# A change to a kernel

A Trainium2 kernel in raw Bass for eight cores. Each change is traced through the code before it is run; then its result is given, and at the end why.

## The inputs

From the reference program:

~~~python
kernel_name = 'mk_adaln_d1_jaxref_1024_43c8be'
def setup_inputs(seed: int = 0):
    np.random.seed(seed)
    _w = jnp.asarray
    def _L0_attn_setup():
        import jax, jax.numpy as jnp
        import numpy as np
        D_MODEL, N_HEADS, N_KV, HEAD_DIM, D_LAT = (1024, 8, 2, 128, 32)
        N_REP = N_HEADS // N_KV
        B, T = (2, 2048)
        key = jax.random.key(seed)
        ks = jax.random.split(key, 8)
        s = lambda fan_in: 1.0 / np.sqrt(fan_in)
        return {'x': jax.random.normal(ks[0], (B, T, D_MODEL), jnp.float32), 'wq': jax.random.normal(ks[1], (D_MODEL, N_HEADS * HEAD_DIM), jnp.float32) * s(D_MODEL), 'wk_down': jax.random.normal(ks[2], (D_MODEL, N_KV * D_LAT), jnp.float32) * s(D_MODEL), 'wv_down': jax.random.normal(ks[3], (D_MODEL, N_KV * D_LAT), jnp.float32) * s(D_MODEL), 'wk_up': jax.random.normal(ks[4], (D_LAT, HEAD_DIM), jnp.float32) * s(D_LAT), 'wv_up': jax.random.normal(ks[5], (D_LAT, HEAD_DIM), jnp.float32) * s(D_LAT), 'wo': jax.random.normal(ks[6], (N_HEADS * HEAD_DIM, D_MODEL), jnp.float32) * s(N_HEADS * HEAD_DIM)}
    _L0_attn_in = _L0_attn_setup()
    def _L0_ffn_setup():
        import jax, jax.numpy as jnp
        import numpy as np
        TOP_K = 2
        key = jax.random.key(seed)
        ks = jax.random.split(key, 8)
        B, T, D, H, E = (2, 2048, 1024, 512, 8)
        s = 1.0 / np.sqrt(D)
        return {'x': jax.random.normal(ks[0], (B, T, D), dtype=jnp.float32), 'W_g': jax.random.normal(ks[1], (D, E), dtype=jnp.float32) * s, 'W_gate': jax.random.normal(ks[2], (E, D, H), dtype=jnp.float32) * s, 'W_up': jax.random.normal(ks[3], (E, D, H), dtype=jnp.float32) * s, 'W_down': jax.random.normal(ks[4], (E, H, D), dtype=jnp.float32) * (1.0 / np.sqrt(H)), 'W_shared_gate': jax.random.normal(ks[5], (D, H), dtype=jnp.float32) * s, 'W_shared_up': jax.random.normal(ks[6], (D, H), dtype=jnp.float32) * s, 'W_shared_down': jax.random.normal(ks[7], (H, D), dtype=jnp.float32) * (1.0 / np.sqrt(H))}
    _L0_ffn_in = _L0_ffn_setup()
    _L0_c = _w((lambda *s: np.random.randn(*s).astype(np.float32) * 0.05)(8, 1024))
    _L0_wmod = _w((lambda *s: np.random.randn(*s).astype(np.float32) * 0.05)(1024, 6 * 1024) * (1024 ** -0.5))
    _d = {
        "L0_attn_x": _L0_attn_in["x"],
        "L0_attn_wq": _L0_attn_in["wq"],
        "L0_attn_wk_down": _L0_attn_in["wk_down"],
        "L0_attn_wv_down": _L0_attn_in["wv_down"],
        "L0_attn_wk_up": _L0_attn_in["wk_up"],
        "L0_attn_wv_up": _L0_attn_in["wv_up"],
        "L0_attn_wo": _L0_attn_in["wo"],
        "L0_ffn_W_g": _L0_ffn_in["W_g"],
        "L0_ffn_W_gate": _L0_ffn_in["W_gate"],
        "L0_ffn_W_up": _L0_ffn_in["W_up"],
        "L0_ffn_W_down": _L0_ffn_in["W_down"],
        "L0_ffn_W_shared_gate": _L0_ffn_in["W_shared_gate"],
        "L0_ffn_W_shared_up": _L0_ffn_in["W_shared_up"],
        "L0_ffn_W_shared_down": _L0_ffn_in["W_shared_down"],
        "L0_c": _L0_c,
        "L0_wmod": _L0_wmod,
    }
    _x0 = _d["L0_attn_x"]
    _d["L0_attn_x"] = jax.random.normal(jax.random.fold_in(jax.random.key(seed), 1), (8, 2048, 1024), dtype=_x0.dtype)
    del _x0
    return _d
~~~

## The kernel

This version passes the check below. Parts that the changes do not touch are left out, as marked.

~~~python
import numpy as np
import ml_dtypes
from contextlib import ExitStack
import concourse.bass as bass
import concourse.mybir as mybir
from concourse.bass_utils import run_bass_kernel_spmd
F32 = mybir.dt.float32
BF16 = mybir.dt.bfloat16
AX = mybir.AxisListType.X
ALU = mybir.AluOpType
ACT = mybir.ActivationFunctionType
T = 2048
D = 1024
NQT = T // 128
NDC = D // 128
LAT = 32
E = 8
# ... lines 18 to 24 left out
NT = T // 128
NR = 39
NV = 6
NX = 4
UNITS = [(c, p, j) for c in range(4) for p in range(4) for j in range(4 * c + 4)]
UNO = {u: n for n, u in enumerate(UNITS)}
NU = len(UNITS)
def units_to(c):
    return sum(4 * (4 * b + 4) for b in range(c))
# ... lines 34 to 40 left out
def held(region):
    s = region // 6
    return (E if s == 0 else s - 1), region % 6
# ... lines 44 to 48 left out
def prep_project(c):
    s = [("pj", c, 4, k) for k in range(4)] + [("k2", c)]
    s += [("pj", c, 0, k) for k in range(4)] + [("pj", c, 1, k) for k in range(4)] + [("kn", c)]
    s += [("pj", c, 2, k) for k in range(4)] + [("pj", c, 3, k) for k in range(4)] + [("q2", c)]
# ... lines 53 to 59 stand in the diff
    for step in range(2 * len(tiles) + 5):
        for n, i in enumerate(tiles):
            k = step - 2 * n
            if 0 <= k < 5:
                s += post(i)[k]
    return s
# ... lines 66 to 73 left out
def weave(main, extra):
    s, k = [], 0
    for n, x in enumerate(main):
        s.append(x)
        is_open = x[0] == "pj" and x[3] < 3
        while k < len(extra) * (n + 1) // len(main) and not (is_open and extra[k][0] in ("mr", "wo")):
            s.append(extra[k])
            k += 1
    return s + extra[k:]
def with_weights(s, w):
# ... lines 84 to 90 stand in the diff
        s.append(("u", u))
# ... lines 92 to 110 left out
def merge_early(units, first, n, second):
    heads = []
    for x in units:
        if x[0] == "u":
            heads.append([x])
        else:
# ... lines 117 to 140 stand in the diff
    if t + 1 < NT + NR:
# ... lines 142 to 146 left out
def schedule():
# ... lines 148 to 150 left out
    for dc in range(NDC + 1):
# ... lines 152 to 157 left out
    rows = [[("mr", m, 0), ("mr", m, 1)] for m in range(6)]
# ... lines 159 to 167 left out
    f = weave(prep_turn(3) + prep_project(3), sums[5] + rows[5])
# ... lines 169 to 205 stand in the diff
        if (t - NT) % 2:
# ... lines 207 to 210 left out
def banks(sched):
    rings = ((0, 1, 2, 3, 4, 5, 6, 7), (6, 7), (2, 3))
    phase, n, at = 0, 0, {}
# ... lines 214 to 225 left out
def build_program():
# ... lines 227 to 237 left out
    dwdown = nc.dram_tensor("w_down", [E, HE, D], F32, kind="ExternalInput")
# ... lines 239 to 243 left out
    d_h2 = nc.dram_tensor("h2_rows", [T, D], BF16, kind="Internal")
    dy = nc.dram_tensor("y", [T + 128, D], F32, kind="ExternalOutput")
# ... lines 246 to 265 left out
    with ctx:
        def sb(name, shape, dt):
            return nc.alloc_sbuf_tensor(name, shape, dt)
        def sem(name):
            return ctx.enter_context(nc.semaphore(name))
        base, _top = nc.bump_sbuf(220800)
        def at(name, shape, dt, off):
            return nc.alloc_sbuf_tensor_at(name, shape, dt, offset=base + off)
# ... lines 274 to 280 left out
        def every_fourth(rows, dc):
            o = 512 * (dc // 4)
            return rows[:, o:o + 512].rearrange("p (a u) -> p u a", u=4)[:, dc % 4, :]
# ... lines 284 to 290 stand in the diff
        q_aug = high("q_aug", [128, 2, 2 * D], BF16, 0)
# ... lines 292 to 297 left out
        xTr = [high("xTr%d" % k, [128, NDC, 128], BF16, 4, 2048 * k) for k in range(2)]
# ... lines 299 to 309 left out
        ca_col = high("ca_col", [128, 8], F32, 9, 4032)
# ... lines 311 to 317 stand in the diff
        rsg = high("rsg", [128, 512], F32, 12, 2048)
# ... lines 319 to 322 left out
        xw = [high("xw%d" % k, [128, D], F32, 18 + k) for k in range(NX)]
# ... lines 324 to 326 left out
        wg_bf = high("wg_bf", [128, NDC, 8], BF16, 23, 2560)
# ... lines 328 to 335 stand in the diff
        r_v = high("r_v", [128, NT, E], F32, 23, 1536)
        r_slot = high("r_slot", [128, NT, E], F32, 23, 1536)
# ... lines 338 to 340 left out
        identb = at("identb", [128, 128], BF16, 198656)
        iota = at("iota", [128, 128], BF16, 198912)
        tri = at("tri", [128, 128], BF16, 199168)
        onesb = at("onesb", [128, 128], BF16, 199424)
        lane_c = at("lane_c", [128, 6], F32, 199680)
# ... lines 346 to 349 left out
        xg = at("xg", [128, 2, D], BF16, 200448)
# ... lines 351 to 354 left out
        yb = at("yb", [128, 2, D], F32, 212736)
        r_m = high("r_m", [128, NT], F32, 8, 0)
        r_n = high("r_n", [128, NT], F32, 8, 64)
        r_w = high("r_w", [128, 2, NT], F32, 8, 128)
        r_res = high("r_res", [128, 2, NT], F32, 8, 256)
        r_hi = high("r_hi", [128, 3, 2 * NT], BF16, 8, 384)
        r_cnt = high("r_cnt", [128, 4, E], F32, 8, 576)
# ... lines 362 to 364 left out
        r_rf = high("r_rf", [128, 2 * NT], F32, 8, 1088)
        r_tf = high("r_tf", [128, 2 * NT], F32, 8, 1216)
# ... lines 367 to 370 left out
        r_pad = high("r_pad", [128, NR], F32, 8, 3008)
# ... lines 372 to 379 stand in the diff
        rr = at("rr", [128, 512], F32, 210688)
        sp = [ctx.enter_context(nc.psum_tensor("sp%d" % i, [128, 2, 512], F32)) for i in range(2)]
        ps = [sp[i // 2][:, i % 2, :] for i in range(4)]
        ps += [ctx.enter_context(nc.psum_tensor("ps%d" % i, [128, 512], F32))[:, :] for i in range(4, 8)]
        psb = [p.bitcast(BF16) for p in ps]
        d_const, d_id, d_c = sem("d_const"), sem("d_id"), sem("d_c")
        d_x = [sem("d_x%d" % k) for k in range(NXR)]
        d_mod = [sem("d_mod%d" % k) for k in range(8)]
        d_wup, d_kd, d_kv = sem("d_wup"), sem("d_kd"), sem("d_kv")
        d_wq = [sem("d_wq%d" % k) for k in range(8)]
# ... lines 390 to 392 left out
        d_x1 = [sem("d_x1%d" % k) for k in range(NX)]
        d_h2w = [sem("d_h2w%d" % k) for k in range(2)]
        d_hg = [sem("d_hg%d" % k) for k in range(4)]
        d_yl = [sem("d_yl%d" % k) for k in range(4)]
        d_y = [sem("d_y%d" % k) for k in range(4)]
# ... lines 398 to 405 left out
        p_s, p_pv, p_out = sem("p_s"), sem("p_pv"), sem("p_out")
        p_xr, p_rt, p_rank, p_map = sem("p_xr"), sem("p_rt"), sem("p_rank"), sem("p_map")
        p_xt, p_g, p_u, p_at, p_dn = sem("p_xt"), sem("p_g"), sem("p_u"), sem("p_at"), sem("p_dn")
        v_self, v_init = sem("v_self"), sem("v_init")
        p_row, v_row = sem("p_row"), sem("v_row")
        v_macc, v_mod, v_wup, v_wo = sem("v_macc"), sem("v_mod"), sem("v_wup"), sem("v_wo")
        v_st, v_hT, v_proj = sem("v_st"), sem("v_hT"), sem("v_proj")
        v_k2, v_knm, v_q2, v_kvb = sem("v_k2"), sem("v_knm"), sem("v_q2"), sem("v_kvb")
# ... lines 414 to 428 stand in the diff
            c, o = lo // 512, 512 * (dc % 4) + lo % 512
# ... lines 430 to 437 left out
        with nc.Block() as block:
            @block.sync
            def _(sync):
# ... lines 441 to 460 left out
                def load_x(i):
                    if i == 0:
                        sync.wait_ge(p_wo, 4)
                    if i >= NX:
                        sync.wait_ge(d_x1[i % NX], 16 * (i // NX))
# ... lines 466 to 500 stand in the diff
                        load_mod(n)
# ... lines 502 to 517 left out
                for dch in range(2):
                    sync.wait_ge(d_sc[dch], 16 * NR)
            @block.gpsimd
            def _(gpsimd):
                gpsimd.dma_start(out=wk_in[:], in_=dwkd.ap().rearrange("(p k) n -> p k n", k=8)).then_inc(d_kd, 16)
                gpsimd.dma_start(out=wv_bf[:], in_=dwvd.ap().rearrange("(p k) n -> p k n", k=8)).then_inc(d_kv, 16)
# ... lines 524 to 530 stand in the diff
                def factors(c):
# ... lines 532 to 551 left out
                def fetch(region, e, q):
# ... lines 553 to 556 left out
                    else:
                        side = 2
                        rows = dwdown[e].rearrange("(c p) n -> p c n", p=128)[:, 2 * (q % 2):2 * (q % 2) + 2, :]
                        dst = w_region(region).rearrange("p (c n) -> p c n", c=2)
                    done = d_ws if e == E else d_w7 if e == 7 else d_wm[side]
                    gpsimd.dma_start(out=dst, in_=rows).then_inc(done, 16)
# ... lines 563 to 571 stand in the diff
                            gpsimd.wait_ge(*n1_done(k))
# ... lines 573 to 591 stand in the diff
                        gpsimd.wait_ge(v_tab, 1)
                    elif k in (12, 13):
                        gpsimd.wait_ge(g_wsd, 8)
                        gpsimd.wait_ge(v_row, 8)
                    elif k == 15:
                        gpsimd.wait_ge(p_wup, 1)
                    elif k == 16:
# ... lines 599 to 609 stand in the diff
# ... lines 610 to 612 left out
# ... lines 613 to 625 stand in the diff
                        gpsimd.wait_ge(v_tab, 1)
                        for k in range(2):
                            gpsimd.wait_ge(d_h2w[k], 16 * (NT // 2))
                    gpsimd.wait_ge(p_xt, t - 1)
# ... lines 630 to 632 left out
                dy_half = dy.ap().rearrange("t (h c) -> (t h) c", h=2)
# ... lines 634 to 641 stand in the diff
# ... lines 642 to 646 left out
# ... lines 647 to 653 stand in the diff
# ... lines 654 to 658 left out
                    elif kind == "n1":
# ... lines 660 to 667 stand in the diff
                        add_routed(n)
            @block.tensor
            def _(pe):
                freed = {}
                def claim(b):
                    if b in freed:
                        pe.wait_ge(*freed.pop(b))
# ... lines 675 to 683 left out
                def wq_transpose(dc):
                    pe.wait_ge(d_wq[dc], 16)
                    b = XB[("wqt", dc)]
# ... lines 687 to 693 stand in the diff
# ... lines 694 to 829 left out
                def router_transpose(i):
                    pe.wait_ge(v_h2, i + 1)
                    b = XB[("xr", i)]
                    claim(b)
                    for dc in range(NDC):
# ... lines 835 to 843 stand in the diff
                        t = pe.matmul(ps[b][:, 0:8], xTr[i % 2][:, dc, :], wg_bf[:, dc, :],
                                      start=(dc == 0), stop=(dc == NDC - 1))
                    t.then_inc(p_rt, 1)
                    freed[b] = (v_lg, i + 1)
                def rank():
                    pe.wait_ge(v_top, 1)
                    claim(3)
                    cols = r_sx[:].rearrange("p a b -> p (a b)")
                    end = E * (NT + 1)
                    pe.matmul(ps[3][:, 0:end], onesb[:], cols[:, 0:end], start=True, stop=False)
                    for n in range(2, NT + 1):
                        pe.matmul(ps[3][:, E * n:end], onesb[:], cols[:, E:E + end - E * n],
# ... lines 856 to 878 stand in the diff
                    claim(4)
                    for dc in range(NDC):
                        m = pe.transpose(psb[4][:, 128 * dc:128 * (dc + 1)], every_fourth(rows, dc), identb[:])
                    m.then_inc(p_xt, 1)
# ... lines 883 to 952 left out
                for item in SCHED:
# ... lines 954 to 984 left out
                    elif kind == "rt":
# ... lines 986 to 993 stand in the diff
# ... lines 994 to 1001 left out
            def _(vec):
                done = [0]
                def then(inst):
                    done[0] += 1
                    inst.then_inc(v_self, 1)
                    vec.wait_ge(v_self, done[0])
# ... lines 1008 to 1151 left out
                def router_copy(i):
                    vec.wait_ge(p_xr, i + 1)
                    if i == 0:
                        vec.wait_ge(p_proj, 24)
                    if i >= 2:
                        vec.wait_ge(p_rt, i - 1)
                    vec.tensor_copy(xTr[i % 2][:].rearrange("p a b -> p (a b)"), psb[XB[("xr", i)]]).then_inc(v_xr, 1)
                def logits(i):
                    vec.wait_ge(p_rt, i + 1)
                    vec.tensor_copy(lg[:, i, :], ps[XB[("rt", i)]][:, 0:8]).then_inc(v_lg, 1)
                def per_tile(v):
                    return v[:, :, None].to_broadcast([128, NT, E])
                def top_sub():
                    vec.wait_ge(v_lg, NT)
                    vec.wait_ge(v_h2, NT)
# ... lines 1167 to 1200 stand in the diff
                                           iota[:, None, 0:16].to_broadcast([128, E, 16]), ALU.is_gt))
                    then(vec.reduce_sum(tiles, r_gt[:], axis=AX))
                    then(vec.tensor_tensor(r_lt[:], iota[:, None, 0:E].to_broadcast([128, E, E]),
                                           iota[:, 0:E, None].to_broadcast([128, E, E]), ALU.is_lt))
# ... lines 1205 to 1213 stand in the diff
                    then(vec.tensor_copy(r_si[:], r_sl[:]))
                    then(vec.tensor_scalar(r_ri[:], r_si[:], 127, None, ALU.bitwise_and))
# ... lines 1216 to 1239 stand in the diff
                    then(vec.tensor_scalar(r_pad[:], r_mp[:, 2, :], lane_c[:, 2:3], lane_c[:, 1:2],
# ... lines 1241 to 1255 left out
                def gated(t):
# ... lines 1257 to 1260 left out
                    vec.tensor_tensor(act_s[:], ps[1][:, :], silu_s[:], ALU.mult).then_inc(v_act, 1)
# ... lines 1262 to 1278 stand in the diff
                                                     gbv[:, cols], ALU.mult, ALU.mult).then_inc(v_y, 1)
# ... lines 1280 to 1288 left out
                for item in SCHED:
# ... lines 1290 to 1316 left out
                    elif kind == "stat":
# ... lines 1318 to 1333 stand in the diff
                        gated(n)
# ... lines 1335 to 1337 left out
            def _(act):
# ... lines 1339 to 1408 left out
                def factors(c, p):
                    n = 4 * c + p
                    act.wait_ge(p_pv, UNO[(c, p, 4 * c + 3)] + 1)
# ... lines 1412 to 1415 left out
                    act.activation(rr[64:128, :], rl[64:128, :], ACT.Exp, scale=-1.0).then_inc(a_rd, 1)
# ... lines 1417 to 1430 stand in the diff
                    act.wait_ge(p_at, t + 1)
                    if t >= 2:
                        act.wait_ge(p_dn, 2 * (t - 1))
                    act.copy(actT[:, t % 2, :, :].rearrange("p a b -> p (a b)"), psb[5][:, 0:512]).then_inc(a_aT, 1)
# ... lines 1435 to 1441 left out
                for item in SCHED:
# ... lines 1443 to 1455 left out
                    elif kind == "u":
# ... lines 1457 to 1466 stand in the diff
                        x_copy(n)
# ... lines 1468 to 1503 left out
~~~

## The check

Each version is built for the chip and then run in the instruction-level simulator with its race detector on. The run must end, and the outputs must be finite and agree with the reference within bounds. A version can fail by a data race, a semaphore race, a deadlock, NaN or inf, wrong values, a read of memory that it has not written, or a refusal by the build. The simulator fills memory that was never written with NaN and refuses most reads of bytes that still belong to an earlier tile.

## Change 1, to the kernel above

~~~diff
--- before.py
+++ after.py
@@ -53,7 +53,7 @@
     s += [("pj", c, 5, k) for k in range(4)] + [("qn", c)]
     return s
 def post(i):
-    ahead = [("ldx", i + 2)] if i + 2 < NT else []
+    ahead = [("ldx", i + 2)] if i + 2 < 14 else []
     return [ahead + [("out", i, 0), ("out", i, 1)], [("stat", i)], [("n", i)], [("xr", i)], [("rt", i)]]
 def post_run(tiles):
     s = []
@@ -84,7 +84,7 @@
     return spread(s, w) if w else s
 LOW, UPP = 0, 24
 def loads(pages, half):
-    return [("w", half + k) for k in pages if held(half + k) not in ((E, 4), (E, 5))]
+    return [("w", half, k) for k in pages if half or held(k) not in ((E, 4), (E, 5))]
 def attention(c):
     s = []
     for u in range(units_to(c), units_to(c + 1)):
@@ -117,24 +117,40 @@
             heads[-1].append(x)
     cut = sum(len(h) for h in heads[:n])
     return merge(units[:cut], first) + merge(units[cut:], second)
-SLOT = {t: t % 4 if t < 12 else t % 2 for t in range(NT)}
-EARLIER = {t: [b for b in range(t) if SLOT[b] == SLOT[t]] for t in range(NT)}
-USES = [sum(SLOT[t] == k for t in range(NT)) for k in range(4)]
-def shared_tile(t):
+ORDER = (0, 1, 2, 12, 3, 13, 4, 14, 5, 15, 6, 7, 8, 9, 10, 11)
+KEPT = 12
+H_AT = [((2, 3, 0, 1)[t % 4] if t < 8 else t % 2) for t in range(NT)]
+H_PREV = [[b for b in range(t) if H_AT[b] == H_AT[t]] for t in range(NT)]
+LOADED = [t for t in range(NT) if ORDER[t] < KEPT]
+Y_AT = dict(zip(LOADED, (0, 1, 2, 0, 1, 2, 0, 1, 2, 0, 1, 0)))
+Y_PREV = {t: [b for b in LOADED if b < t and Y_AT[b] == Y_AT[t]] for t in LOADED}
+Y_USES = [sum(Y_AT[t] == k for t in LOADED) for k in range(3)]
+PLACE = {2: 10, 10: 2, 8: 11, 11: 8}
+def shared_tile(t, rest, sort):
     s = [("g", t)]
     if t:
         s.append(("at", t - 1))
+    if t < 4:
+        s += [("out", 12 + t, 0), ("out", 12 + t, 1), ("stat", 12 + t)]
     s.append(("u2", t))
+    if t < 4:
+        s.append(("n", 12 + t))
+    s += sort[:1]
     if t + 1 < NT:
         s.append(("xt", t + 1))
+    if 1 <= t < 5:
+        s.append(("xr", 11 + t))
+    s += sort[1:2]
     if t:
         s.append(("dn", t - 1))
+    if 1 <= t < 5:
+        s.append(("rt", 11 + t))
+    s += sort[2:] + rest
     if t + 3 < NT:
         s.append(("lh", t + 3))
-    if 2 < t + 2 < 14:
-        s.append(("ly", t + 2))
-    if t in (13, 14):
-        s.append(("ly", t + 1))
+    for b in LOADED[2:]:
+        if t == max([b - 2] + [e + 1 for e in Y_PREV[b]]):
+            s.append(("ly", b))
     return s
 def routed_tile(t):
     s = [("g", t), ("at", t - 1), ("u2", t)]
@@ -169,37 +185,24 @@
     f = with_weights(f, loads((12, 13, 14, 15), LOW) + loads((20, 21), LOW))
     f += [("ldx", 0), ("ldx", 1)] + with_weights(post_run(range(0, 3)), loads((22, 23), LOW) + loads((6, 14), UPP))
     s += merge(attention(2), f)
-    f = with_weights(post_run(range(3, 12)), loads(range(8), LOW) + loads((0,), UPP))
+    f = with_weights(post_run(range(3, 12)), loads(range(8), LOW))
     w = [("lws", 0), ("lws", 1)]
     for n in range(8):
         w += [("wsd", n)] + ([("lws", n + 2)] if n < 6 else [])
-    f = weave(f, w) + loads((12, 13), UPP)
+    f = weave(f, w) + loads((12, 13), UPP) + [("ldx", 14), ("ldx", 15)]
+    f += [("lh", 0), ("lh", 1), ("ly", 0), ("ly", 1)]
     s += merge(attention(3), f)
-    s += [("pv", NU - 2), ("pv", NU - 1), ("nz", 3, 3), ("tail", 0)]
-    s += [("lh", 0), ("lh", 1), ("lh", 2), ("ly", 0), ("ly", 1), ("ly", 2)]
-    rest = {n: [] for n in range(-1, NT)}
-    for n, i in enumerate(range(12, 16)):
-        for k in range(5):
-            rest[n - 1 + (k + 1) // 2 if k else n - 1] += post(i)[k]
-    s += rest[-1]
-    s.append(("xt", 0))
-    early = loads((20, 21, 22, 4, 5), UPP)
-    late = loads((7, 9, 10, 11, 18, 19, 8, 23, 1, 2, 3), UPP)
+    s += [("pv", NU - 2), ("pv", NU - 1), ("nz", 3, 3), ("tail", 0), ("xt", 0)]
+    s += [("lh", 2)] + loads((9, 1, 3), UPP)
+    rest = {3: loads((7, 10, 11), UPP), 5: loads((0, 18), UPP), 6: loads((19,), UPP), 8: loads((20,), UPP),
+            11: loads((21,), UPP), 13: [("s_f", 0)] + loads((4, 5, 22), UPP)}
+    sort = {4: [("none", 0), ("none", 0), ("s_a", 0)], 5: [("s_b", 0)], 6: [("s_b", 1)],
+            7: [("s_d", 0), ("s_c", 0), ("s_d", 1)], 8: [("s_d", 2)],
+            9: [("hot", 0)], 10: [("hot", 1), ("map", 0)], 11: [("hot", 2), ("map", 1)], 12: [("hot", 3), ("map", 2)],
+            13: [("none", 0), ("map", 3)]}
     for t in range(NT):
-        s += shared_tile(t)
-        s += rest[t]
-        if t == 4:
-            s += [("s_a", 0), ("s_b", 0)] + early
-        if t == 5:
-            s += [("s_c", 0), ("s_d", 0)]
-        if t == 7:
-            s.append(("s_e", 0))
-        if t == 8:
-            s.append(("s_f", 0))
-        if t >= 8:
-            s += late[:2]
-            del late[:2]
-    s += [("gat", NT), ("gat", NT + 1), ("xt", NT), ("gat", NT + 2)]
+        s += shared_tile(t, rest.get(t, []), sort.get(t, []))
+    s += [("gat", NT), ("gat", NT + 1)] + loads((8, 23, 2), UPP) + [("xt", NT), ("gat", NT + 2)]
     last = [("w7", q) for q in range(6)]
     for t in range(NT, NT + NR):
         s += routed_tile(t)
@@ -284,7 +287,7 @@
         def low(name, shape, dt, page, off=0):
             return at(name, shape, dt, 4096 * (LOW + page) + off)
         def high(name, shape, dt, page, off=0):
-            return at(name, shape, dt, 4096 * (UPP + page) + off)
+            return at(name, shape, dt, 4096 * (UPP + PLACE.get(page, page)) + off)
         wm = low("wm", [128, 8, D], F32, 0)
         xr = low("xr", [128, NXR, D], F32, 8)
         hT = low("hT", [128, 8, 2 * D], BF16, 16)
@@ -311,7 +314,7 @@
         knm = high("knm", [8, 2, 4], F32, 9, 4064)
         wqT = high("wqT", [128, 2, 8, 128], BF16, 10)
         wo_pk = high("wo_pk", [128, 2, D], BF16, 10)
-        wq_in = high("wq_in", [128, 4, 2 * D], BF16, 11)
+        wq_in = [high("wq_in%d" % k, [128, 2 * D], BF16, 11 + k) for k in range(4)]
         q2 = high("q2", [128, 4, 512], BF16, 11)
         lnt = high("lnt", [128, D], F32, 11)
         wsd_in = [high("wsd_in%d" % k, [128, 512], F32, 12 + k) for k in range(2)]
@@ -328,8 +331,8 @@
         st_bn = high("st_bn", [128, 2, 2, 6], F32, 23, 2688)
         st_mv = high("st_mv", [128, NT, 2], F32, 23, 2784)
         st_l = high("st_l", [128, NQT, 4], F32, 23, 3040)
-        r_map = [high("r_map%d" % k, [128, 8, NV, NR], BF16, pg) for k, pg in enumerate((7, 9, 10, 11))]
-        r_col = [high("r_col%d" % k, [128, NT, 128], BF16, 18 + k) for k in range(2)]
+        r_map = [high("r_map%d" % k, [128, 8, NV, NR], BF16, 4 + k) for k in range(2)]
+        r_col = [high("r_col%d" % k, [128, 8, 128], BF16, 22, 2048 * k) for k in range(2)]
         r_p = high("r_p", [128, NT, E], F32, 23)
         r_s1 = high("r_s1", [128, NT, E], F32, 23, 512)
         r_s2 = high("r_s2", [128, NT, E], F32, 23, 1024)
@@ -372,8 +375,8 @@
         r_ex = high("r_ex", [128, 3, NR], F32, 8, 3168)
         nb = at("nb", [128, 4, D], BF16, 212736)
         pT = at("pT", [128, 4, 2, 512], BF16, 200448)
-        h_rows = [xg[:, 0, :], xg[:, 1, :]] + [high("h_rows%d" % k, [128, D], BF16, 1, 2048 * (k - 2))[:, :] for k in (2, 3)]
-        y_rows = [yb[:, 0, :], yb[:, 1, :]] + [high("y_rows%d" % k, [128, D], F32, k)[:, :] for k in (2, 3)]
+        h_rows = [xg[:, 0, :], xg[:, 1, :]] + [high("h_rows%d" % k, [128, D], BF16, 0, 2048 * (k - 2))[:, :] for k in (2, 3)]
+        y_rows = [yb[:, 0, :], yb[:, 1, :], high("y_rows2", [128, D], F32, 2)[:, :]]
         nln = at("nln", [8, 512], F32, 208640)
         bbf = at("bbf", [8, 512], BF16, 210688)
         rl = at("rl", [128, 512], F32, 208640)
@@ -414,15 +417,20 @@
         v_z, v_x1, v_xr, v_h2 = sem("v_z"), sem("v_x1"), sem("v_xr"), sem("v_h2")
         v_mv, v_ln, v_lg = sem("v_mv"), sem("v_ln"), sem("v_lg")
         v_sub, v_top, v_hot, v_tab = sem("v_sub"), sem("v_top"), sem("v_hot"), sem("v_tab")
+        v_slot, v_col = sem("v_slot"), sem("v_col")
         v_act, v_y = sem("v_act"), sem("v_y")
         a_c, a_n1, a_hT = sem("a_c"), sem("a_n1"), sem("a_hT")
         a_wqT, a_wq, a_proj, a_bd = sem("a_wqT"), sem("a_wq"), sem("a_proj"), sem("a_bd")
         a_exp, a_ln, a_rd, a_rexp, a_silu = sem("a_exp"), sem("a_ln"), sem("a_rd"), sem("a_rexp"), sem("a_silu")
-        a_xt, a_aT, a_hot = sem("a_xt"), sem("a_aT"), sem("a_hot")
+        a_xt, a_aT, a_hot, a_xr = sem("a_xt"), sem("a_aT"), sem("a_hot"), sem("a_xr")
         g_rs1, g_rstd, g_n1 = sem("g_rs1"), sem("g_rstd"), sem("g_n1")
         g_wsd, g_part = sem("g_wsd"), sem("g_part")
         SCHED = schedule()
         XB = banks(SCHED)
+        def y_place(t):
+            return xw[ORDER[t] % NX][:, :] if ORDER[t] >= KEPT else y_rows[Y_AT[t]]
+        def xr_done(i):
+            return (v_xr, i + 1) if i < KEPT else (a_xr, i - KEPT + 1)
         def n1_done(i):
             return (a_n1, i + 1) if i < 4 else (g_n1, i - 3)
         def hT_at(dc, lo, w):
@@ -466,35 +474,38 @@
                         sync.wait_ge(v_ln, i - NX + 1)
                     sync.dma_start(out=xw[i % NX][:], in_=dx[128 * i:128 * (i + 1), :]).then_inc(d_xw[i % NX], 16)
                 def store_x1(i):
+                    if i >= KEPT:
+                        return
                     sync.wait_ge(v_x1, 2 * (i + 1))
                     sync.dma_start(out=dy[128 * i:128 * (i + 1), :], in_=xw[i % NX][:]).then_inc(d_x1[i % NX], 16)
                 def store_h2(i):
                     sync.wait_ge(v_h2, i + 1)
                     sync.dma_start(out=d_h2[128 * i:128 * (i + 1), :], in_=h2o[:, i % 2, :]).then_inc(d_h2w[i % 2], 16)
                 def load_h2(t):
-                    k = SLOT[t]
-                    if EARLIER[t]:
-                        sync.wait_ge(p_xt, EARLIER[t][-1] + 1)
+                    k, i = H_AT[t], ORDER[t]
+                    if H_PREV[t]:
+                        sync.wait_ge(p_xt, H_PREV[t][-1] + 1)
                     elif k < 2:
                         sync.wait_ge(p_pv, NU)
                     else:
-                        sync.wait_ge(p_s, NU)
-                    sync.wait_ge(d_h2w[t % 2], 16 * (t // 2 + 1))
-                    sync.dma_start(out=h_rows[k], in_=d_h2[128 * t:128 * (t + 1), :]).then_inc(d_hg[k], 16)
+                        sync.wait_ge(p_s, units_to(3))
+                    sync.wait_ge(d_h2w[i % 2], 16 * (i // 2 + 1))
+                    sync.dma_start(out=h_rows[k], in_=d_h2[128 * i:128 * (i + 1), :]).then_inc(d_hg[k], 16)
                 def load_y(t):
-                    k = SLOT[t]
-                    if EARLIER[t]:
-                        sync.wait_ge(d_y[k], 16 * len(EARLIER[t]))
+                    k, i = Y_AT[t], ORDER[t]
+                    if Y_PREV[t]:
+                        sync.wait_ge(d_y[k], 16 * len(Y_PREV[t]))
                     elif k < 2:
                         sync.wait_ge(p_tr, 16)
                     else:
                         sync.wait_ge(p_pv, NU)
-                    sync.wait_ge(d_x1[t % NX], 16 * (t // NX + 1))
-                    sync.dma_start(out=y_rows[k], in_=dy[128 * t:128 * (t + 1), :]).then_inc(d_yl[k], 16)
+                    sync.wait_ge(d_x1[i % NX], 16 * (i // NX + 1))
+                    sync.dma_start(out=y_rows[k], in_=dy[128 * i:128 * (i + 1), :]).then_inc(d_yl[k], 16)
                 def store_y(t):
-                    k = SLOT[t]
+                    i = ORDER[t]
                     sync.wait_ge(v_y, 2 * (t + 1))
-                    sync.dma_start(out=dy[128 * t:128 * (t + 1), :], in_=y_rows[k]).then_inc(d_y[k], 16)
+                    sync.dma_start(out=dy[128 * i:128 * (i + 1), :], in_=y_place(t)
+                                   ).then_inc(d_x1[i % NX] if i >= KEPT else d_y[Y_AT[t]], 16)
                 for item in SCHED:
                     kind, n = item[0], item[1]
                     if kind == "ml":
@@ -524,7 +535,7 @@
                 gpsimd.dma_start(out=wg_bf[:].rearrange("p (h u) n -> p h u n", h=2), in_=dwg.ap().rearrange("(h p u) n -> p h u n", h=2, u=4)).then_inc(d_kv, 16)
                 wq_k = dwq.ap().rearrange("(p k) n -> k p n", k=8)
                 for dc in range(NDC):
-                    gpsimd.dma_start(out=wq_in[:, dc // 2, D * (dc % 2):D * (dc % 2 + 1)], in_=wq_k[dc]).then_inc(d_wq[dc], 16)
+                    gpsimd.dma_start(out=wq_in[dc // 2][:, D * (dc % 2):D * (dc % 2 + 1)], in_=wq_k[dc]).then_inc(d_wq[dc], 16)
                 def load_wo(h):
                     gpsimd.dma_start(out=wo_in[:, h // 2, D * (h % 2):D * (h % 2 + 1)],
                                      in_=dwo[128 * h:128 * (h + 1), :]).then_inc(d_wo[h // 4], 16)
@@ -563,9 +574,9 @@
                 def weights_last(q):
                     gpsimd.wait_ge(p_dn, 2 * NT)
                     fetch(q, 7, q)
-                def weights(region):
-                    k = region % 24
-                    if region < UPP:
+                def weights(half, k):
+                    region = UPP + PLACE.get(k, k) if half else k
+                    if half == LOW:
                         if k < 8:
                             gpsimd.wait_ge(v_macc, 48)
                         elif k < 16:
@@ -573,19 +584,19 @@
                         else:
                             gpsimd.wait_ge(p_proj, 6 * ((k - 16) // 2 + 1))
                     elif k == 0:
-                        gpsimd.wait_ge(p_s, units_to(3))
-                    elif k == 1:
-                        gpsimd.wait_ge(p_xt, 12)
-                    elif k in (2, 3):
-                        gpsimd.wait_ge(d_y[k], 16 * USES[k])
-                    elif k in (7, 9, 10, 11, 18, 19):
-                        gpsimd.wait_ge(p_map, 1)
-                    elif k == 4:
-                        gpsimd.wait_ge(p_rt, NT)
-                    elif k == 5:
-                        gpsimd.wait_ge(p_xr, NT)
-                        for b in range(2):
-                            gpsimd.wait_ge(d_h2w[b], 16 * (NT // 2))
+                        gpsimd.wait_ge(p_xt, 6)
+                    elif k in (1, 9):
+                        gpsimd.wait_ge(p_s, NU)
+                    elif k == 2:
+                        gpsimd.wait_ge(d_y[k], 16 * Y_USES[k])
+                    elif k == 3:
+                        gpsimd.wait_ge(p_pv, NU)
+                    elif k in (4, 5, 22):
+                        gpsimd.wait_ge(p_map, 4)
+                    elif k in (7, 10):
+                        gpsimd.wait_ge(p_out, 2 * NT)
+                    elif k == 11:
+                        gpsimd.wait_ge(v_h2, NT)
                     elif k in (6, 14):
                         gpsimd.wait_ge(p_row, 8)
                     elif k in (8, 23):
@@ -599,11 +610,8 @@
                         gpsimd.wait_ge(v_kvb, 1)
                     elif k == 17:
                         gpsimd.wait_ge(p_mod, 2)
-                    elif k in (20, 21):
+                    elif k in (18, 19, 20, 21):
                         gpsimd.wait_ge(d_x1[k - 18], 16 * (NT // NX))
-                        gpsimd.wait_ge(v_ln, NT)
-                    elif k == 22:
-                        gpsimd.wait_ge(v_ln, NT)
                     fetch(region, *held(region))
                 def scale_wsd(n):
                     if n == 0:
@@ -613,13 +621,12 @@
                     cols = slice(512 * (n % 2), 512 * (n % 2 + 1))
                     gpsimd.tensor_tensor(w_of(16 + n, E), wsd_in[n % 2][:], gbv[:, cols],
                                          ALU.mult).then_inc(g_wsd, 1)
-                def weight_parts():
-                    gpsimd.wait_ge(v_hot, 1)
-                    for q in range(4):
-                        hot = r_map[q][:, :, 2, :]
-                        for k in range(3):
-                            part = r_hi[:, k, 8 * q:8 * q + 8, None].to_broadcast([128, 8, NR])
-                            gpsimd.tensor_tensor(r_map[q][:, :, 3 + k, :], hot, part, ALU.mult).then_inc(g_part, 1)
+                def weight_parts(q):
+                    gpsimd.wait_ge(v_hot, q + 1)
+                    hot = r_map[q % 2][:, :, 2, :]
+                    for k in range(3):
+                        part = r_hi[:, k, 8 * q:8 * q + 8, None].to_broadcast([128, 8, NR])
+                        gpsimd.tensor_tensor(r_map[q % 2][:, :, 3 + k, :], hot, part, ALU.mult).then_inc(g_part, 1)
                 def gather(t):
                     r = t - NT
                     if r == 0:
@@ -634,8 +641,10 @@
                 def add_routed(t):
                     r = t - NT
                     if r == 0:
-                        for x in range(4):
-                            gpsimd.wait_ge(d_y[x], 16 * USES[x])
+                        for x in range(3):
+                            gpsimd.wait_ge(d_y[x], 16 * Y_USES[x])
+                        for x in range(NX):
+                            gpsimd.wait_ge(d_x1[x], 16 * (NT // NX))
                     for dch in range(2):
                         cols = slice(512 * dch, 512 * (dch + 1))
                         gpsimd.wait_ge(v_y, 2 * t + dch + 1)
@@ -647,7 +656,7 @@
                 for item in SCHED:
                     kind, n = item[0], item[1]
                     if kind == "w":
-                        weights(n)
+                        weights(n, item[2])
                     elif kind == "w7":
                         weights_last(n)
                     elif kind == "lwo":
@@ -660,8 +669,8 @@
                         normalise1(n)
                     elif kind == "stat":
                         rstd(n)
-                    elif kind == "s_d":
-                        weight_parts()
+                    elif kind == "hot":
+                        weight_parts(n)
                     elif kind == "gat":
                         gather(n)
                     elif kind == "dn" and n >= NT:
@@ -687,7 +696,7 @@
                     claim(b)
                     for h in range(8):
                         t = pe.transpose(psb[b][:, 128 * h:128 * (h + 1)],
-                                         wq_in[:, dc // 2, D * (dc % 2) + 128 * h:D * (dc % 2) + 128 * (h + 1)], identb[:])
+                                         wq_in[dc // 2][:, D * (dc % 2) + 128 * h:D * (dc % 2) + 128 * (h + 1)], identb[:])
                     t.then_inc(p_wqt, 1)
                     freed[b] = (a_wqT, dc + 1)
                 def wq_fold(dc):
@@ -835,9 +844,9 @@
                         m = pe.transpose(psb[b][:, 128 * dc:128 * (dc + 1)],
                                          every_fourth(h2o[:, i % 2, :], dc), identb[:])
                     m.then_inc(p_xr, 1)
-                    freed[b] = (v_xr, i + 1)
+                    freed[b] = xr_done(i)
                 def router(i):
-                    pe.wait_ge(v_xr, i + 1)
+                    pe.wait_ge(*xr_done(i))
                     b = XB[("rt", i)]
                     claim(b)
                     for dc in range(NDC):
@@ -856,23 +865,24 @@
                                   start=False, stop=False, skip_group_check=True)
                     t = pe.matmul(ps[3][:, 0:end], tri[:], cols[:, E:E + end], start=False, stop=True)
                     t.then_inc(p_rank, 1)
-                    freed[3] = (v_hot, 1)
-                def slot_map():
-                    pe.wait_ge(v_hot, 2)
-                    pe.wait_ge(a_hot, 4)
-                    pe.wait_ge(g_part, 12)
-                    claim(2)
-                    for n in range(2 * NT):
-                        t = pe.matmul(ps[2][:, 0:NV * NR], r_col[n // NT][:, n % NT, :],
-                                      r_map[n // 8][:, n % 8, :, :].rearrange("p a b -> p (a b)"),
-                                      start=(n == 0), stop=(n == 2 * NT - 1))
+                    freed[3] = (v_slot, 1)
+                def slot_map(q):
+                    pe.wait_ge(v_col, q + 1)
+                    pe.wait_ge(a_hot, q + 1)
+                    pe.wait_ge(g_part, 3 * (q + 1))
+                    if q == 0:
+                        claim(2)
+                    for n in range(8):
+                        t = pe.matmul(ps[2][:, 0:NV * NR], r_col[q % 2][:, n, :],
+                                      r_map[q % 2][:, n, :, :].rearrange("p a b -> p (a b)"),
+                                      start=(q == 0 and n == 0), stop=(q == 3 and n == 7))
                     t.then_inc(p_map, 1)
                     freed[2] = (v_tab, 1)
                 w_reg, w_place, w_twice = [None, None], [None, None], [None, None]
                 def x_transpose(t):
                     if t < NT:
-                        pe.wait_ge(d_hg[SLOT[t]], 16 * (len(EARLIER[t]) + 1))
-                        rows = h_rows[SLOT[t]]
+                        pe.wait_ge(d_hg[H_AT[t]], 16 * (len(H_PREV[t]) + 1))
+                        rows = h_rows[H_AT[t]]
                     else:
                         pe.wait_ge(d_xg[t % 2], 16 * ((t - NT) // 2 + 1))
                         rows = xg[:, t % 2, :]
@@ -986,8 +996,8 @@
                         router(n)
                     elif kind == "s_c":
                         rank()
-                    elif kind == "s_e":
-                        slot_map()
+                    elif kind == "map":
+                        slot_map(n)
                     elif kind == "xt":
                         x_transpose(n)
                     elif kind == "g":
@@ -1167,34 +1177,34 @@
                     vec.wait_ge(p_out, 2 * NT)
                     then(vec.reduce_max(r_m[:], lg[:], axis=AX))
                     vec.tensor_tensor(r_p[:], lg[:], per_tile(r_m[:]), ALU.subtract).then_inc(v_sub, 1)
-                def top_two():
-                    e8 = r_cnt[:, 3, :]
+                def pick(k):
+                    e8, sel = r_cnt[:, 3, :], (r_s1, r_s2)[k]
+                    then(vec.reduce_max(r_w[:, k, :], r_p[:], axis=AX))
+                    then(vec.tensor_tensor(r_v[:], r_p[:], per_tile(r_w[:, k, :]), ALU.is_ge))
+                    then(vec.tensor_tensor(r_v[:], r_v[:], e8[:, None, :].to_broadcast([128, NT, E]), ALU.mult))
+                    then(vec.tensor_reduce(r_n[:], r_v[:], AX, ALU.min))
+                    then(vec.tensor_tensor(sel[:], r_v[:], per_tile(r_n[:]), ALU.is_equal))
+                def top_one():
                     vec.memset(r_sx[:], 0.0)
-                    then(vec.tensor_scalar_add(e8, iota[:, 0:E], -float(E)))
+                    then(vec.tensor_scalar_add(r_cnt[:, 3, :], iota[:, 0:E], -float(E)))
                     vec.wait_ge(a_rexp, 1)
                     then(vec.reduce_sum(r_m[:], r_p[:], axis=AX))
                     then(vec.reciprocal(r_m[:], r_m[:]))
                     then(vec.tensor_tensor(r_p[:], r_p[:], per_tile(r_m[:]), ALU.mult))
-                    for k, sel in enumerate((r_s1, r_s2)):
-                        then(vec.reduce_max(r_w[:, k, :], r_p[:], axis=AX))
-                        then(vec.tensor_tensor(r_v[:], r_p[:], per_tile(r_w[:, k, :]), ALU.is_ge))
-                        then(vec.tensor_tensor(r_v[:], r_v[:], e8[:, None, :].to_broadcast([128, NT, E]), ALU.mult))
-                        then(vec.tensor_reduce(r_n[:], r_v[:], AX, ALU.min))
-                        then(vec.tensor_tensor(sel[:], r_v[:], per_tile(r_n[:]), ALU.is_equal))
-                        if k == 0:
-                            then(vec.scalar_tensor_tensor(r_p[:], sel[:], -2.0, r_p[:], ALU.mult, ALU.add))
+                    pick(0)
+                def top_two():
+                    then(vec.scalar_tensor_tensor(r_p[:], r_s1[:], -2.0, r_p[:], ALU.mult, ALU.add))
+                    pick(1)
                     vec.tensor_tensor(r_sx[:, 1:NT + 1, :], r_s1[:], r_s2[:], ALU.add).then_inc(v_top, 1)
-                def one_hots():
-                    vec.wait_ge(p_pv, NU)
-                    for x in range(2):
-                        vec.wait_ge(d_x1[x], 16 * (NT // NX))
-                    tiles, first, last = r_cnt[:, 0, :], r_cnt[:, 1, :], r_cnt[:, 2, :]
+                def split_weights():
                     wf, rf = r_w[:].rearrange("p a b -> p (a b)"), r_res[:].rearrange("p a b -> p (a b)")
                     then(vec.tensor_copy(r_hi[:, 0, :], wf))
                     then(vec.tensor_tensor(rf, wf, r_hi[:, 0, :], ALU.subtract))
                     then(vec.tensor_copy(r_hi[:, 1, :], rf))
                     then(vec.tensor_tensor(rf, rf, r_hi[:, 1, :], ALU.subtract))
                     then(vec.tensor_copy(r_hi[:, 2, :], rf))
+                def expert_starts():
+                    tiles, first, last = r_cnt[:, 0, :], r_cnt[:, 1, :], r_cnt[:, 2, :]
                     vec.wait_ge(p_rank, 1)
                     then(vec.tensor_scalar_mul(tiles, ps[3][:, E * NT:E * (NT + 1)], 1.0 / 128))
                     then(vec.tensor_tensor(r_gt[:], tiles[:, :, None].to_broadcast([128, E, 16]),
@@ -1205,9 +1215,12 @@
                     then(vec.tensor_tensor(r_lt[:], r_lt[:], tiles[:, None, :].to_broadcast([128, E, E]), ALU.mult))
                     then(vec.reduce_sum(first, r_lt[:], axis=AX))
                     then(vec.tensor_tensor(last, first, tiles, ALU.add))
-                    then(vec.scalar_tensor_tensor(r_slot[:], first[:, None, :].to_broadcast([128, NT, E]), 128.0,
-                                                  ps[3][:, 0:E * NT].rearrange("p (a b) -> p a b", b=E),
-                                                  ALU.mult, ALU.add))
+                def token_slots():
+                    first = r_cnt[:, 1, :]
+                    vec.scalar_tensor_tensor(r_slot[:], first[:, None, :].to_broadcast([128, NT, E]), 128.0,
+                                             ps[3][:, 0:E * NT].rearrange("p (a b) -> p a b", b=E),
+                                             ALU.mult, ALU.add).then_inc(v_slot, 1)
+                    vec.wait_ge(v_slot, 1)
                     for k, sel in enumerate((r_s1, r_s2)):
                         then(vec.tensor_tensor(sel[:], sel[:], r_slot[:], ALU.mult))
                         then(vec.reduce_sum(r_sl[:, NT * k:NT * (k + 1)], sel[:], axis=AX))
@@ -1216,24 +1229,26 @@
                     then(vec.tensor_copy(r_rf[:], r_ri[:]))
                     then(vec.tensor_scalar(r_ri[:], r_si[:], 7, None, ALU.logical_shift_right))
                     then(vec.tensor_copy(r_tf[:], r_ri[:]))
-                    for q in range(4):
-                        m = vec.tensor_tensor(r_map[q][:, :, 2, :],
-                                              r_tf[:, 8 * q:8 * q + 8, None].to_broadcast([128, 8, NR]),
-                                              iota[:, None, 0:NR].to_broadcast([128, 8, NR]), ALU.is_equal)
-                    m.then_inc(v_hot, 1)
-                    vec.wait_ge(v_hot, 1)
-                    for q in range(4):
-                        vec.tensor_tensor(r_map[q][:, :, 1, :], r_map[q][:, :, 2, :],
-                                          iota[:, 8 * (q % 2):8 * (q % 2) + 8, None].to_broadcast([128, 8, NR]),
-                                          ALU.mult)
-                    for k in range(2):
-                        m = vec.tensor_tensor(r_col[k][:],
-                                              r_rf[:, NT * k:NT * (k + 1), None].to_broadcast([128, NT, 128]),
-                                              iota[:, None, :].to_broadcast([128, NT, 128]), ALU.is_equal)
-                    m.then_inc(v_hot, 1)
+                def one_hots(q):
+                    b, part = q % 2, slice(8 * q, 8 * q + 8)
+                    if q == 0:
+                        vec.wait_ge(p_rt, NT)
+                        vec.wait_ge(p_xr, NT)
+                        for x in range(2):
+                            vec.wait_ge(d_h2w[x], 16 * (NT // 2))
+                    elif q >= 2:
+                        vec.wait_ge(p_map, q - 1)
+                    vec.tensor_tensor(r_map[b][:, :, 2, :], r_tf[:, part, None].to_broadcast([128, 8, NR]),
+                                      iota[:, None, 0:NR].to_broadcast([128, 8, NR]), ALU.is_equal).then_inc(v_hot, 1)
+                    vec.tensor_tensor(r_col[b][:], r_rf[:, part, None].to_broadcast([128, 8, 128]),
+                                      iota[:, None, :].to_broadcast([128, 8, 128]), ALU.is_equal)
+                    vec.wait_ge(v_hot, q + 1)
+                    vec.tensor_tensor(r_map[b][:, :, 1, :], r_map[b][:, :, 2, :],
+                                      iota[:, 8 * b:8 * b + 8, None].to_broadcast([128, 8, NR]),
+                                      ALU.mult).then_inc(v_col, 1)
                 def slot_tables():
                     last = r_cnt[:, 2, :]
-                    vec.wait_ge(p_map, 1)
+                    vec.wait_ge(p_map, 4)
                     then(vec.tensor_copy(r_mp[:].rearrange("p a b -> p (a b)"), ps[2][:, 0:NV * NR]))
                     then(vec.scalar_tensor_tensor(r_tok[:], r_mp[:, 1, :], 128.0, r_mp[:, 0, :], ALU.mult, ALU.add))
                     vec.tensor_copy(idx_g[:], r_tok[:])
@@ -1262,17 +1277,18 @@
                 def down(t):
                     r = t - NT
                     if r < 0:
-                        vec.wait_ge(d_yl[SLOT[t]], 16 * (len(EARLIER[t]) + 1))
+                        if t in Y_AT:
+                            vec.wait_ge(d_yl[Y_AT[t]], 16 * (len(Y_PREV[t]) + 1))
                     elif r < 2:
                         vec.wait_ge(v_tab, 1)
-                        vec.wait_ge(d_y[r], 16 * USES[r])
+                        vec.wait_ge(d_y[r], 16 * Y_USES[r])
                     for dch in range(2):
                         cols = slice(512 * dch, 512 * (dch + 1))
                         if r > 1:
                             vec.wait_ge(d_sc[dch], 16 * (r - 1))
                         vec.wait_ge(p_dn, 2 * t + dch + 1)
                         if t < NT:
-                            row = y_rows[SLOT[t]][:, cols]
+                            row = y_place(t)[:, cols]
                             vec.tensor_tensor(row, row, ps[6 + dch][:, :], ALU.add).then_inc(v_y, 1)
                         else:
                             vec.scalar_tensor_tensor(yb[:, t % 2, cols], ps[6 + dch][:, :], w_slot[:, r:r + 1],
@@ -1318,16 +1334,18 @@
                         stat(n)
                     elif kind == "n":
                         normalise(n)
-                    elif kind == "xr":
+                    elif kind == "xr" and n < KEPT:
                         router_copy(n)
                     elif kind == "rt":
                         logits(n)
                     elif kind == "s_a":
                         top_sub()
                     elif kind == "s_b":
-                        top_two()
+                        (top_one, top_two)[n]()
                     elif kind == "s_d":
-                        one_hots()
+                        (split_weights, expert_starts, token_slots)[n]()
+                    elif kind == "hot":
+                        one_hots(n)
                     elif kind == "s_f":
                         slot_tables()
                     elif kind == "u2":
@@ -1417,14 +1435,19 @@
                 def top_exp():
                     act.wait_ge(v_sub, 1)
                     act.activation(r_p[:], r_p[:], ACT.Exp).then_inc(a_rexp, 1)
-                def hot_rows():
-                    act.wait_ge(v_hot, 1)
-                    for q in range(4):
-                        act.activation(r_map[q][:, :, 0, :], r_map[q][:, :, 2, :], ACT.Copy,
-                                       scale=lane_c[:, 0:1]).then_inc(a_hot, 1)
+                def router_copy(i):
+                    act.wait_ge(p_xr, i + 1)
+                    act.wait_ge(p_rt, i - 1)
+                    act.copy(xTr[i % 2][:].rearrange("p a b -> p (a b)"), psb[XB[("xr", i)]]).then_inc(a_xr, 1)
+                def hot_rows(q):
+                    act.wait_ge(v_hot, q + 1)
+                    act.activation(r_map[q % 2][:, :, 0, :], r_map[q % 2][:, :, 2, :], ACT.Copy,
+                                   scale=lane_c[:, 0:1]).then_inc(a_hot, 1)
                 def x_copy(t):
                     act.wait_ge(p_xt, t + 1)
-                    if t >= 2:
+                    if t < 2:
+                        act.wait_ge(p_pv, NU)
+                    else:
                         act.wait_ge(p_u, t - 1)
                     act.copy(xT[t % 2][:].rearrange("p a b -> p (a b)"), psb[4]).then_inc(a_xt, 1)
                 def act_copy(t):
@@ -1457,10 +1480,12 @@
                         exponent(n)
                     elif kind == "nz":
                         factors(n, item[2])
-                    elif kind == "s_b":
+                    elif kind == "xr" and n >= KEPT:
+                        router_copy(n)
+                    elif kind == "s_b" and n == 0:
                         top_exp()
-                    elif kind == "s_d":
-                        hot_rows()
+                    elif kind == "hot":
+                        hot_rows(n)
                     elif kind == "at":
                         act_copy(n)
                     elif kind == "xt":
~~~

### Trace

1. Hunks in order.
- `post`: `ldx` stops at tile 13. `loads` yields `(half, k)`.
- `ORDER`, `KEPT`, `H_AT`, `Y_AT`, `PLACE` replace `SLOT`. `shared_tile` interleaves tiles 12..15 and the sort.
- `schedule`: `ldx` 14/15, `lh` 0/1 and `ly` 0/1 move into attention 3. Weight loads are re-timed.
- `high` swaps pages 2/10 and 8/11. `wq_in` is split.
- `r_map` drops to two buffers (pages 4, 5), `r_col` to two halves of page 22. `h_rows` 2/3 move to page 0; three `y_rows` remain.
- New semaphores `v_slot`, `v_col`, `a_xr`.
- Sync: `store_x1` skips kept tiles; `store_y` may raise `d_x1`.
- Gpsimd: waits in `weights`, `weight_parts(q)`, `add_routed`.
- PE: `xr_done`, `slot_map(q)`, `rank` frees bank 3 on `v_slot`.
- DVE: sort split up, `down` uses `y_place`.
- ACT: `router_copy`, `hot_rows(q)`, a `p_pv` wait in `x_copy`.

2. Page swap. `wq_in` was 4 x 4096 B from page 11; its pieces now start at logical 11..14, physical 8, 12, 13, 14, all written and read through `wq_in[dc // 2]`. `q_aug` is 2*2048*2 = 8192 B on pages 0 and 1, unswapped. `wo_pk` and `q2` are 4096 B each. `weights` maps `region = UPP + PLACE.get(k, k)`, so residents and loads move together. Some declarations are left out, so a further spanning buffer cannot be excluded.

3. Are all upper regions still fetched? Printed loads: 6,14 / 12,13 / 9,1,3 / 7,10,11 / 0,18 / 19 / 20 / 21 / 4,5,22 / 8,23,2 make 21 pages. The old lists, 6,14,0,12,13, then 20,21,22,4,5, then eleven late ones, also make 21. The set is equal.

4. `h_rows`. `H_AT` is 2,3,0,1,2,3,0,1,0,1,... Slots 2/3 sit on page 0 and wait `p_s >= units_to(3)`, the wait that page's weight load had before. `lh` 4 waits `p_xt >= 1`. `lh` 8 (slot 0, previous 6) waits `p_xt >= 7`; `xt` 6 and `lh` 8 both stand in tile 5, in that order. The last trip, `lh` 15 in tile 12, follows `xt` 13. Page 0's weights wait `p_xt >= 6`, which is `xt` 5, the last reader of slot 3. Gather 16 waits `p_xt >= 15`, the reader of `xg[:, 0]` at t=14.

5. Does `lh` read token rows before their store? t=3 is tile 12: `n` 12 is in tile 0 before `lh` 3, and the wait is `d_h2w[0] >= 112`, seven stores. t=5, 7, 9 (tiles 13, 14, 15) are loaded in tiles 2, 4, 6, while `n` runs in tiles 1, 2, 3. Ordered.

6. `y_rows`. LOADED is 0,1,2,4,6,8,10,11,12,13,14,15; slot 0 holds 0,4,10,13,15, slot 1 holds 1,6,11,14, slot 2 holds 2,8,12, so `Y_USES` = 5,4,3. `ly` 4 comes at t=2 after `dn` 0; `ly` 10 at t=8; `ly` 15 at max(13,14)=14, after `dn` 13, waiting `d_y[0] >= 64`. The sync queue never meets a load before the store it needs.

7. Kept tiles. `ldx` 14 waits `d_x1[2] >= 48` and `v_ln >= 11`, both due from tile 10. Tiles 12..15 occupy `xw[0..3]`. `dn` 3, 5, 7, 9 add into them in tiles 4, 6, 8, 10, after `n` 12..15 in tiles 0..3 on the same DVE queue. `store_y` waits `v_y` and raises `d_x1` to 64. Can that meet another wait wrongly? `load_y` asks at most 48, already guaranteed on sync by the `ldx` 12..15 waits. Pages 18..21 ask 64, which only these stores give; their loads stand in tiles 5, 6, 8, 11, after the matching `dn`. `add_routed` also waits for all four.

8. `r_map`: 8*6*39*2 = 3744 B fits a page; each `r_col` half is 2048 B. The first write waits `p_rt`, `p_xr` and both `d_h2w`, which were formerly the waits of the weight loads on pages 4 and 5. Page 22's old condition was `v_ln`; `top_sub` has waited `v_h2 >= 16` earlier on the same queue.

9. Reuse for q=2: DVE waits `p_map >= 1`; ACT and Pool start only on `v_hot >= 3`, raised after that wait. PE waits `v_col`, `a_hot` and `g_part` at 3, 3, 9. `v_col` rides on the instruction after `r_col`; the Trainium skill's PSUM page gives the VectorE queue as strict FIFO. Last trip q=3 waits 4, 4, 12 and closes the group; `slot_tables` waits `p_map >= 4`.

10. Bank 2 stays open over tiles 10..13. Does anything else start there? Visible users are 1 (`act_s`), 4 (`xt`), 5 (`at`), 6/7 (`dn`) and 3 (`rank`); `xr`/`rt` end by tile 4. The skill's zero-region rule concerns one bank, so other banks do not disturb the sum. `start` is true only for q=0, n=0.

11. `rank` in tile 7 waits `v_top` from `s_b` 1 in tile 6. `expert_starts` and `token_slots` both read bank 3, and only the latter raises `v_slot`. `r_slot` shares bytes with `r_v`, whose writes each went through `then`. Weight parts read `r_hi`, finished in `s_d` 0.

12. `a_xr`: tile 12 gives 1, tile 15 gives 4, matching `i - KEPT + 1`. ACT waits `p_rt >= i - 1`, so the earlier read of `xTr[i % 2]` is over. ACT may read PSUM and write SBUF.

13. `xt` 0 no longer hangs on a load that waited `p_pv`. `pT` covers 200448..208640, and `xT` may lie there; the new `act.wait_ge(p_pv, NU)` for t < 2 covers that.

14. `g` 0 now precedes `out` 12, whereas the old order put `out` 12, and so the last attention result, first. Could the first SiLU write over `rr` (210688) while the last product reads it? The place of `silu_s`, the reader of `rr` and the pv bank's release are left out. The printed `claim(4)` in `xt` may order part of it. This cannot be decided from printed lines.

15. Deadlock: gpsimd meets 7, 10, 11 at the end of tile 3, after `stat` 15 and with `out`/`n` 15 already queued elsewhere. Pages 0/18 in tile 5 need `xt` 5 and `dn` 3, both in tile 4. No cycle appears.

16. The riskiest visible access is the in-place add and store in `xw`, closed by `d_x1 >= 64` before pages 18..21 are filled. The `rr` question of step 14 remains the main doubt, as a possible data race. The forecast is a pass, with moderate confidence.

Verdict before the run: it passes the check (chance of passing: 62 in 100).

### Result

The version passed the check. It also gave the right result on a Trainium2 chip.

## Why change 1 passed

A near version deadlocked:

~~~text
DeadlockException: Deadlock detected!
simulate(): machine quiescent with 5 timeline(s) still parked — deadlock:
  Core 0: SP waits for an instruction of its own.
  Core 0: SP is stuck at I-499 (EventSemaphore, just before kernel.py:502): d_y0 (Sem152) is 48 and must be >= 64. SP I-503 (DMACopy, kernel.py:506) would add 16, but comes 4 instructions after this wait, on the same engine; 1 more instruction would add to it.
  Core 0: PL is stuck at I-762 (EventSemaphore, just after kernel.py:636): d_y0 (Sem152) is 48 and must be >= 80. SP I-503 (DMACopy, kernel.py:506) would add 16, but comes 4 instructions after I-499, where SP is stuck; 1 more instruction would add to it.
[cut]
~~~

From that version to this one:

~~~diff
--- before.py
+++ after.py
@@ -149,6 +149,7 @@
     if t + 3 < NT:
         s.append(("lh", t + 3))
-    if t + 2 in Y_AT:
-        s.append(("ly", t + 2))
+    for b in LOADED[2:]:
+        if t == max([b - 2] + [e + 1 for e in Y_PREV[b]]):
+            s.append(("ly", b))
     return s
 def routed_tile(t):
@@ -193,5 +194,5 @@
     s += merge(attention(3), f)
     s += [("pv", NU - 2), ("pv", NU - 1), ("nz", 3, 3), ("tail", 0), ("xt", 0)]
-    s += [("lh", 2), ("ly", 2)] + loads((9, 1, 3), UPP)
+    s += [("lh", 2)] + loads((9, 1, 3), UPP)
     rest = {3: loads((7, 10, 11), UPP), 5: loads((0, 18), UPP), 6: loads((19,), UPP), 8: loads((20,), UPP),
             11: loads((21,), UPP), 13: [("s_f", 0)] + loads((4, 5, 22), UPP)}
~~~

The easiest break is a row reload queued on SP ahead of the store that must release its slot. `load_y` waits `d_y[k]` for all of `Y_PREV[t]`, and `store_y` raises it on the same queue, so list order decides. Slot 0 serves steps 0, 4, 10, 13 and 15: the load for 15 waits `16 * 4` = 64, and the fourth increment is the store of 13. That store needs `v_y` from `dn` 13, which stands in tile 14.

The near version used `if t + 2 in Y_AT`, putting that load in tile 13. Its run shows this: `d_y0` is 48 (steps 0, 4, 10), must be 64, and the store that would raise it comes 4 instructions later on SP. Pool, waiting for 80 = 16 * `Y_USES[0]`, is stuck behind it.

This version places it by `t == max([b - 2] + [e + 1 for e in Y_PREV[b]])`, giving max(13, 14) = 14, and within a tile `ly` follows `dn`. The rule is in the code and the message: a queue cannot pass its own unmet wait.

The old condition also holds at t = 0, so with the explicit `("ly", 2)` step 2 was listed twice. The second hunk removes one; no run shows what the repeat alone would do.

The trace in hindsight. Step 6 decided it: it recomputed the slots, put `ly` 15 "at max(13,14)=14, after `dn` 13", waiting 64, and so closed the exact place where the near version stops. The recount agrees: 21 upper regions in the printed loads of both versions (pages 15 to 17, which `weights` also handles, are not among them), `Y_USES` 5, 4, 3, `r_map` 3744 B, `d_h2w[0]` 112 for tile 12, and 48 and 64 on `d_x1`.

Steps 2, 13 and 14 rested on left-out lines: other buffers that may span swapped pages, where `xT` lies, and who reads `rr`. The pass settles step 14's doubt and step 2's for the simulator, and the chip run gave the right result. Step 15's absence of a cycle is borne out.

To carry over. When buffer slots are re-dealt unevenly among tiles and one queue both reloads and stores them, check for every reload, the last ones above all, that the store its wait counts comes earlier on that queue.
